# A change to a kernel

A Trainium2 kernel in raw Bass. Each change is traced through the code before it is run; then its result is given, and at the end why.

## The inputs

From the reference program:

~~~python
kernel_name = 'mk_decoder_postln_d2_seqx_r8_4d0361'
~~~

The reference program's inputs, by name, type and shape:

~~~text
x: float32 [4, 256, 128]
ctx_1024: float32 [4, 256, 128]
L0_attn_Wq: float32 [128, 1024]
L0_attn_bq: float32 [1024]
L0_attn_Wk: float32 [128, 1024]
L0_attn_bk: float32 [1024]
L0_attn_Wv: float32 [128, 1024]
L0_attn_bv: float32 [1024]
L0_attn_Wo: float32 [1024, 128]
L0_attn_bo: float32 [128]
L0_xattn_Wq: float32 [128, 1024]
L0_xattn_Wkv: float32 [128, 2048]
L0_xattn_Wo: float32 [1024, 128]
L0_xattn_null_kv: float32 [2, 64]
L0_xattn_q_scale: float32 [64]
L0_xattn_k_scale: float32 [64]
L0_xattn_ln_in_g: float32 [128]
L0_xattn_ln_in_b: float32 [128]
L0_xattn_ln_ctx_g: float32 [128]
L0_xattn_ln_ctx_b: float32 [128]
L0_xattn_ln_out_g: float32 [128]
L0_xattn_ln_out_b: float32 [128]
L0_ffn_ln1_g: float32 [128]
L0_ffn_ln1_b: float32 [128]
L0_ffn_ln2_g: float32 [128]
L0_ffn_ln2_b: float32 [128]
L0_ffn_Wq: float32 [128, 128]
L0_ffn_bq: float32 [128]
L0_ffn_Wk: float32 [128, 128]
L0_ffn_bk: float32 [128]
L0_ffn_Wv: float32 [128, 128]
L0_ffn_bv: float32 [128]
L0_ffn_Wp: float32 [128, 128]
L0_ffn_bp: float32 [128]
L0_ffn_gate_W: float32 [128, 8]
L0_ffn_gate_b: float32 [8]
L0_ffn_exp_W1: float32 [8, 128, 512]
L0_ffn_exp_b1: float32 [8, 512]
L0_ffn_exp_W2: float32 [8, 512, 128]
L0_ffn_exp_b2: float32 [8, 128]
L1_attn_Wq: float32 [128, 128]
L1_attn_bq: float32 [128]
L1_attn_Wk: float32 [128, 128]
L1_attn_bk: float32 [128]
L1_attn_Wv: float32 [128, 128]
L1_attn_bv: float32 [128]
L1_ffn_w1_w: float32 [512, 128]
L1_ffn_w1_s: float32 [512]
L1_ffn_w2_w: float32 [512, 128]
L1_ffn_w2_s: float32 [512]
L1_ffn_h1_w: float32 [512, 512]
L1_ffn_h1_s: float32 [512]
L1_ffn_h2_w: float32 [512, 512]
L1_ffn_h2_s: float32 [512]
L1_ffn_w3_w: float32 [128, 512]
L1_ffn_w3_s: float32 [128]
~~~

## The kernel

This version passes the check below. Parts that the changes do not touch are left out, as marked.

~~~python
from contextlib import ExitStack
import concourse.bass as bass
from concourse import mybir
F32 = mybir.dt.float32
BF16 = mybir.dt.bfloat16
I32 = mybir.dt.int32
U32 = mybir.dt.uint32
ALU = mybir.AluOpType
ACT = mybir.ActivationFunctionType
AX = mybir.AxisListType
B, S, D = 4, 256, 128
P = 128
NC = B * S // P
CB = S // P
H, A = 16, 64
PAIRS = H // 2
HD = D // H
# ... lines 18 to 20 left out
NORM_EPS = 1e-12
# ... lines 22 to 34 left out
class Chain:
    def __init__(self, eng, sem, base=0):
        self.eng, self.sem, self.base, self.n = eng, sem, base, 0
    def done(self, ins):
        self.n += 1
        ins.then_inc(self.sem, 1)
    def step(self, ins):
        self.done(ins)
        self.eng.wait_ge(self.sem, self.base + self.n)
def decoder(nc, t, upto=99):
    ctx = ExitStack()
    with ctx:
        wide = ctx.enter_context(ExitStack())
        scope = [ctx]
        def sb(name, shape, dt=F32):
            return scope[0].enter_context(nc.sbuf_tensor(name, shape, dt))
        def sem(name):
            return ctx.enter_context(nc.semaphore(name))
        RING = 4
        ring = ctx.enter_context(nc.psum_tensor("ring", [P, RING, 512], F32))
        ptb = ctx.enter_context(nc.psum_tensor("ptb", [P, CB, 512], F32))
        obank = ctx.enter_context(nc.psum_tensor("obank", [P, 512], F32))
        misc = ctx.enter_context(nc.psum_tensor("misc", [P, 512], F32))
        x_res = sb("x_res", [P, NC, D])
        ctx_tok = sb("ctx_tok", [P, NC, D])
        cols = sb("cols", [P, NCOLS])
        rows = sb("rows", [P, NROWS])
        ident = sb("ident", [P, P])
# ... lines 63 to 69 left out
        def col(name, i=0, lo=0, hi=P):
            o = COLS[name][0] + i
            return cols[lo:hi, o:o + 1]
        def row(name):
            o, w = ROWS[name]
            return rows[:, o:o + w]
        def rowb(name, n):
            return row(name).unsqueeze(1).broadcast_to([P, n, ROWS[name][1]])
        st = sb("st", [P, NC, 6])
        mv = sb("mv", [P, NC, 2])
        veps = sb("veps", [P, NC])
        rstd = sb("rstd", [P, NC])
        xn_all = sb("xn_all", [P, NC * P])
        hat = sb("hat", [P, NC, D])
        y = sb("y", [P, CB, D])
        y2 = sb("y2", [P, CB, D])
        scrap = sb("scrap", [P, 1])
        scope[0] = wide
        A_wq, A_wk, A_wv = sb("A_wq", [P, H * A]), sb("A_wk", [P, H * A]), sb("A_wv", [P, H * A])
        A_wo = sb("A_wo", [P, PAIRS, D])
        B_wq, B_wkv = sb("B_wq", [P, H * A]), sb("B_wkv", [P, 2 * H * A])
        B_wo = sb("B_wo", [P, PAIRS, D])
        xTa, cn_all = sb("xTa", [P, NC * P]), sb("cn_all", [P, NC * P])
        vtok = [sb(f"vtok{i}", [P, CB, H * A]) for i in range(2)]
        ktok = [sb(f"ktok{i}", [P, CB, H * A]) for i in range(2)]
        ksq = sb("ksq", [P, CB * H, A])
        kss, krn = sb("kss", [P, CB * H]), sb("krn", [P, CB * H])
        qT = [sb(f"qT{i}", [P, S]) for i in range(2)]
        qT_all = [sb(f"qT_all{i}", [P, PAIRS, S]) for i in range(2)]
        qsq = sb("qsq", [P, PAIRS, S])
        kz = [sb(f"kz{i}", [P, 2, S]) for i in range(2)]
        probs = [sb(f"probs{i}", [P, CB, 2, S]) for i in range(4)]
        probsT = [sb(f"probsT{i}", [P, 2, CB, S]) for i in range(2)]
        oT = [sb(f"oT{i}", [P, PAIRS, S]) for i in range(2)]
        ssn = sb("ssn", [P, 2, 8 * PAIRS])
        rqt = sb("rqt", [P, 4 * PAIRS])
        def stats(n):
            return sb(n, [P, 2, PAIRS, CB, 2])
        negmax, sums, rsum, prq, nrq, snr, mins, pn, pnarg = map(
            stats, ["negmax", "sums", "rsum", "prq", "nrq", "snr", "mins", "pn", "pnarg"])
        pnt, pnT = sb("pnt", [P, CB, H]), sb("pnT", [H, S])
        nqk, wnull, blk = sb("nqk", [P, 1]), sb("wnull", [P, H]), sb("blk", [P, 2])
        nvz, nvwo = sb("nvz", [P, PAIRS, H]), sb("nvwo", [H, D])
        nkr, nks = sb("nkr", [P, A]), sb("nks", [P, 1])
        wtmp = ksq[:, 0:H, :]
# ... lines 115 to 117 left out
        loadA, loadC, loadX = sem("loadA"), sem("loadC"), sem("loadX")
        loadW = {n: sem("load_" + n) for n in ("A_wq", "A_wk", "A_wv", "A_wo", "B_wq", "B_wkv", "B_wo")}
        def ln_stats(ch, src, n):
            for i in range(n):
                ins = nc.vector.bn_stats(st[:, i, :], src(i))
            ch.step(ins)
            for i in range(n):
                ins = nc.vector.bn_aggr(mv[:, i, :], st[:, i, :])
            return ins
        def ln_power(ch, n):
            ch.step(nc.gpsimd.tensor_tensor(veps[:, 0:n], mv[:, 0:n, 1], const[:, 1, 0:n], ALU.add))
            return nc.gpsimd.tensor_tensor(rstd[:, 0:n], veps[:, 0:n], half[:, 0:n], ALU.pow)
        TL = 3
        NP = 2 * B * PAIRS
# ... lines 132 to 148 stand in the diff
            else:
                extras[s0 + 17].append(("X", b, 0))
                dve_extras[s0 + 15].append(("xnorm", b))
                dve_extras[s0 + 16].append(("xhat", b))
            for c in range(CB):
                extras[s0 + 12 + c].append(("out", bb, c))
            dve_extras[s0 + 14].append(("apply", bb))
            if cross:
# ... lines 157 to 169 stand in the diff
                misc_at["pair", s] = len(misc_at)
# ... lines 171 to 185 stand in the diff
        var_ready, rstd_ready = sem("var_ready"), sem("rstd_ready")
        xhat_ready, c_hat_ready = sem("xhat_ready"), sem("c_hat_ready")
        cstat, crstd, chat = sem("cstat"), sem("crstd"), sem("chat")
        null_ss, null_pow, null_ready, consts_ready = sem("null_ss"), sem("null_pow"), sem("null_ready"), sem("consts_ready")
        wide_dve, wide_pool = sem("wide_dve"), sem("wide_pool")
        def ln_rstd(pool, ch, n):
            pool.wait_ge(var_ready, n + 1)
            ch.step(nc.gpsimd.tensor_tensor(lve[:, :], lmv[:, n % 2, :, 1], const[:, 1, 0:CB], ALU.add))
            nc.gpsimd.tensor_tensor(lrs[:, n % 2, :], lve[:, :], half[:, 0:CB], ALU.pow).then_inc(rstd_ready, 1)
            return n + 1
# ... lines 196 to 204 stand in the diff
                for dst, src in [(C_wq, "C_wq"), (C_wk, "C_wk"), (C_wv, "C_wv"), (C_wp, "C_wp"), (M_gw, "M_gw"), (M_b2, "M_b2")]:
# ... lines 206 to 219 stand in the diff
                        act.wait_ge(o_done, g + 1)
                        if bb >= 2 and q == 0:
                            act.wait_ge(misc_done, misc_at["out", bb - 2, CB - 1] + 1)
                        if bb < B:
                            nc.scalar.activation(oT[bb % 2][:, q, :], obank[:, 0:S], ACT.Identity, bias=col("A_bv", q)).then_inc(o_free, 1)
                        else:
                            nc.scalar.copy(oT[bb % 2][:, q, :], obank[:, 0:S]).then_inc(o_free, 1)
                    if s < NP:
                        q = s % PAIRS
                        act.wait_ge(misc_done, misc_at["pair", s] + 1)
                        if s >= 2:
                            act.wait_ge(ring_done, ring_at["S", s - 2, 1] + 1)
                        lo, hi = slice(0, A), slice(A, P)
                        if s < B * PAIRS:
                            nc.scalar.activation(qT[s % 2][:, :], misc[:, 0:S], ACT.Identity, bias=col("A_bq", q), scale=-float(A) ** -0.5)
                            nc.scalar.activation(kz[s % 2][lo, 0, :], misc[lo, S:2 * S], ACT.Identity, bias=col("A_bk", q, 0, A))
                            ins = nc.scalar.activation(kz[s % 2][hi, 1, :], misc[hi, S:2 * S], ACT.Identity, bias=col("A_bk", q, A, P))
                        else:
# ... lines 238 to 243 stand in the diff
                        i = bb % 2
                        act.wait_ge(max_ready, g + 1)
                        if g >= 4:
                            act.wait_ge(pt_done, g - 3)
                        if bb >= B:
                            nc.scalar.activation(pn[:, i, q, :, :], pnarg[:, i, q, :, :], ACT.Exp)
                        for c in range(CB):
                            for h in range(2):
                                ins = nc.scalar.activation(
                                    probs[g % 4][:, c, h, :], ring[:, ring_at["S", g, c] % RING, h * S:(h + 1) * S], ACT.Exp,
# ... lines 254 to 265 stand in the diff
                            nc.scalar.copy(vtok[b % 2][:, c, hf * 512:(hf + 1) * 512], src).then_inc(ring_free, 1)
                        elif kind == "K":
                            if b >= 1 and r == 0:
                                act.wait_ge(ksum_ready, b)
                            if b >= 2 and r == 0:
                                act.wait_ge(misc_done, misc_at["pair", PAIRS * (B + b - 1) - 1] + 1)
                            nc.scalar.activation(ksq[:, c * H + hf * 8:c * H + hf * 8 + 8, :].rearrange("p h a -> p (h a)"), src, ACT.Square)
# ... lines 273 to 290 stand in the diff
                    n = ring_at[key]
                    if n >= RING:
                        pe.wait_ge(ring_free, n - RING + 1)
                    return ring[:, n % RING, :]
# ... lines 295 to 307 stand in the diff
                            ins = nc.tensor.matmul(misc[:, S:2 * S], A_wk[:, q * P:(q + 1) * P], xb, start=True, stop=True)
                        else:
                            if q == 0:
                                pe.wait_ge(khat_ready, bb - B + 1)
                            for c in range(CB):
                                ins = nc.tensor.transpose(misc[:, c * P:(c + 1) * P], ktok[bb % 2][:, c, q * P:(q + 1) * P], ident[:, :])
                        ins.then_inc(misc_done, 1)
                    if 1 <= s <= NP:
                        g = s - 1
                        bb, q = g // PAIRS, g % PAIRS
                        pe.wait_ge(misc_free, misc_at["pair", g] + 1)
                        qs = qT[g % 2][:, :] if bb < B else qT_all[bb % 2][:, q, :]
# ... lines 320 to 387 stand in the diff
                                ins = nc.tensor.transpose(misc[0:H, c * P:(c + 1) * P], pnt[:, c, :], ident[:, :])
                            ins.then_inc(misc_done, 1)
                        elif kind == "out":
                            c = r
                            misc_bank(e)
                            pe.wait_ge(loadW["A_wo" if b < B else "B_wo"], 16)
                            pe.wait_ge(o_free, PAIRS * (b + 1))
# ... lines 395 to 408 left out
                        elif kind == "C":
                            misc_bank(e)
                            pe.wait_ge(chat, 4 * b + 4)
                            for i in range(4):
                                ins = nc.tensor.transpose(misc[:, i * P:(i + 1) * P], hat[:, 4 * b + i, :], ident[:, :])
                            ins.then_inc(misc_done, 1)
                        elif kind == "NV":
                            misc_bank(e)
                            pe.wait_ge(consts_ready, 3)
                            pe.wait_ge(loadW["B_wo"], 16)
# ... lines 419 to 424 stand in the diff
                dve.wait_ge(loadC, 16)
                nc.vector.tensor_scalar(cols[:, 0:PAIRS], cols[:, 0:PAIRS], -float(A) ** -0.5, None, ALU.mult).then_inc(consts_ready, 1)
                for i in range(2):
                    ins = nc.vector.memset(kz[i][:, :, :], 0.0)
                ins.then_inc(consts_ready, 1)
# ... lines 430 to 449 stand in the diff
                    for c in range(CB):
                        ins = nc.vector.bn_stats(lst[:, c, :], src[:, c, :])
                    ch.step(ins)
                    for c in range(CB):
                        ins = nc.vector.bn_aggr(lmv[:, i, c, :], lst[:, c, :])
                    ins.then_inc(var_ready, 1)
                    lns[0] += 1
                def ln_end(dst, src):
                    i = (lns[0] - 1) % 2
                    dve.wait_ge(rstd_ready, lns[0])
                    for c in range(CB):
                        ins = nc.vector.tensor_scalar(dst[:, c, :], src[:, c, :], lmv[:, i, c, 0:1], lrs[:, i, c:c + 1], ALU.subtract, ALU.mult)
                    return ins
                for s in range(STEPS):
# ... lines 464 to 470 left out
                    if 2 <= s <= NP + 1:
                        g = s - 2
                        bb, q = g // PAIRS, g % PAIRS
# ... lines 474 to 483 left out
                    if 1 <= s <= NP:
                        g = s - 1
                        bb, q = g // PAIRS, g % PAIRS
# ... lines 487 to 496 left out
                        if bb >= B:
                            if q == 0:
                                dve.wait_ge(rq_ready, bb - B + 1)
                            ch.step(ins)
                            ch.step(nc.vector.tensor_tensor(mins[:, i, q, :, :], mins[:, i, q, :, :], nulls(bb - B, q), ALU.min))
# ... lines 502 to 552 stand in the diff
                            if b < B:
                                nc.vector.tensor_tensor(y[:, r, :], misc[:, 0:D], x_res[:, CB * b + r, :], ALU.add).then_inc(misc_free, 1)
                            else:
                                nc.vector.tensor_copy(y[:, r, :], misc[:, 0:D]).then_inc(misc_free, 1)
                            if r == CB - 1:
                                dve.wait_ge(misc_free, misc_at[e] + 1)
                                ln_begin(y)
                        elif kind in ("X", "CX"):
                            gain, bias = ("B_in_g", "B_in_b") if kind == "X" else ("C_ln1_g", "C_ln1_b")
                            dve.wait_ge(misc_done, misc_at[e] + 1)
                            nc.vector.tensor_scalar(xn_all[:, b * S:(b + 1) * S], misc[:, 0:S], col(gain), col(bias), ALU.mult,
                                                    ALU.add).then_inc(misc_free, 1)
                        elif kind == "C":
                            dve.wait_ge(misc_done, misc_at[e] + 1)
                            nc.vector.tensor_scalar(cn_all[:, b * 512:(b + 1) * 512], misc[:, :], col("B_ctx_g"), col("B_ctx_b"), ALU.mult,
                                                    ALU.add).then_inc(misc_free, 1)
# ... lines 569 to 574 stand in the diff
                pool.wait_ge(cst, 1)
                nc.gpsimd.affine_select(out=ident[:, :], in_=ident[:, :], compare_op=ALU.not_equal, fill=1.0,
                                        base=0, pattern=[[-1, P]], channel_multiplier=1).then_inc(cst, 1)
                for k, value in enumerate(CONSTS):
                    nc.gpsimd.memset(const[:, k, :], value).then_inc(cst, 1)
                pool.wait_ge(cst, 2 + len(CONSTS))
                ch = Chain(pool, wide_pool)
                pool.wait_ge(cstat, 1)
                ln_power(ch, NC).then_inc(crstd, 1)
                pool.wait_ge(null_ss, 1)
                nc.gpsimd.tensor_tensor(nks[:, :], nks[:, :], half[:, 0:1], ALU.pow).then_inc(null_pow, 1)
# ... lines 586 to 588 left out
                nc.gpsimd.affine_select(out=hmask[:, :], in_=hmask[:, :], compare_op=ALU.is_ge, fill=0.0,
                                        base=HD - 1, pattern=[[HD, H]], channel_multiplier=-1)
                ch.step(nc.gpsimd.memset(causal[:, :], 0.0))
                nc.gpsimd.affine_select(out=causal[:, :], in_=causal[:, :], compare_op=ALU.is_ge, fill=MASKED,
                                        base=0, pattern=[[-1, P]], channel_multiplier=1)
# ... lines 594 to 599 stand in the diff
                            nc.gpsimd.tensor_tensor(krn[:, :], kss[:, :], half[:, 0:CB * H], ALU.pow).then_inc(krn_ready, 1)
                        elif kind == "qsum":
                            def flat(x):
                                return x[:, b % 2, :, :, :].rearrange("p a c h -> p (a c h)")
                            pool.wait_ge(qsum_ready, b + 1)
                            ch.step(nc.gpsimd.tensor_tensor(rqt[:, :], rqt[:, :], half[:, 0:4 * PAIRS], ALU.pow))
                            nc.gpsimd.tensor_tensor(flat(prq), rqt[:, :], const[:, 2, 0:4 * PAIRS], ALU.mult)
# ... lines 607 to 615 stand in the diff
        if upto > 1:
            G = 4
            NG = H // G
            NGR = B * NG
            CT = 2
# ... lines 621 to 624 left out
            loadF = sem("loadF")
# ... lines 626 to 650 left out
            for b in range(B):
                s0 = NG * b
# ... lines 653 to 664 left out
            with nc.Block() as block:
# ... lines 666 to 675 left out
                def _(pe):
                    pe.wait_ge(loadN, 96)
                    for s in range(FIRST, CSTEPS):
# ... lines 679 to 722 left out
                        for e in c_extras[s]:
# ... lines 724 to 726 left out
                            xb = xn_all[:, b * S:(b + 1) * S]
# ... lines 728 to 795 left out
                def _(dve):
                    ch = Chain(dve, c_dve_steps)
                    for s in range(FIRST, CSTEPS):
# ... lines 799 to 809 left out
                        for u, (heads, c) in enumerate(tiles):
# ... lines 811 to 816 left out
                            if CT <= s < NGR + CT:
# ... lines 818 to 822 left out
                                src = ptb[:, n % 2, :].rearrange("p (h q) -> p h q", q=P)
# ... lines 824 to 846 left out
                        for e in c_extras[s]:
# ... lines 848 to 850 left out
                            xb = x_res[:, CB * b:CB * b + CB, :]
# ... lines 852 to 953 left out
            with nc.Block() as block:
                @block.tensor
                def _(pe):
# ... lines 957 to 961 left out
                    for step in ORDER:
                        for f in before[step]:
# ... lines 964 to 968 left out
                            bank = xbank(f)
# ... lines 970 to 1026 left out
                        elif kind in ("hid1", "hid2"):
                            hf = u
                            w, src = (F_h1, f_a) if kind == "hid1" else (F_h2, f_b)
                            if i == 0:
                                pe.wait_ge(t_ring_free, t_ring_at[kind, hf, 0])
                            bank = t_bank((kind, hf, i))
# ... lines 1033 to 1094 left out
                def _(dve):
# ... lines 1096 to 1137 left out
                    def mix(hf):
# ... lines 1139 to 1144 left out
                        ss = ssum[:, i0:i1, :]
# ... lines 1146 to 1160 left out
                    for step in ORDER:
                        for f in before[step]:
                            kind, hf, i = f
                            xh = x_res[:, HT * hf:HT * hf + HT, :]
                            if f in x_at:
# ... lines 1166 to 1169 left out
                                bank = xbank(f)
# ... lines 1171 to 1295 left out
~~~

## The check

Each version is built for the chip and then run in the instruction-level simulator with its race detector on. The run must end, and the outputs must be finite and agree with the reference within bounds. A version can fail by a data race, a semaphore race, a deadlock, NaN or inf, wrong values, a read of memory that it has not written, or a refusal by the build. The simulator fills memory that was never written with NaN and refuses most reads of bytes that still belong to an earlier tile.

## Change 1, to the kernel above

~~~diff
--- before.py
+++ after.py
@@ -132,17 +132,18 @@
         STEPS = NP + 2 * TL + 8
         extras = {s: [] for s in range(STEPS)}
         dve_extras = {s: [] for s in range(STEPS)}
+        ssq_at = {}
         for bb in range(2 * B):
             s0, b, cross = PAIRS * bb, bb % B, bb >= B
             for r in range(4):
-                extras[s0 + r].append(("V", bb, r))
+                extras[s0 - 4 + r if bb else r].append(("V", bb, r))
                 if cross:
                     extras[s0 - 8 + r].append(("K", b, r))
-                    extras[s0 - 6 + r].append(("Q", b, r))
+                    extras[s0 - 7 + r].append(("Q", b, r))
+                    ssq_at[s0 - 5 + r] = (b, r)
             if cross:
                 dve_extras[s0 - 4].append(("ksum", b))
                 dve_extras[s0 - 2].append(("khat", b))
-                extras[s0 - 2].append(("ssq", b, 0))
                 dve_extras[s0 - 1].append(("qsum", b))
                 dve_extras[s0 + 10].append(("pnt", b))
                 extras[s0 + 11].append(("pnT", b, 0))
@@ -157,13 +158,16 @@
                 dve_extras[s0 + 15].append(("apply2", b))
                 dve_extras[s0 + 16].append(("cnorm", b))
                 dve_extras[s0 + 17].append(("chat", b))
-                extras[s0 + 17].append(("CX", b, 0))
-        extras[3].append(("C", 0, 0))
-        extras[4].append(("C", 1, 0))
-        extras[6].append(("NV", 0, 0))
-        dve_extras[5].append(("null_key", 0))
-        for s in range(STEPS):
-            extras[s].sort(key=lambda e: e[0] not in "VKQ")
+                extras[s0 + 18].append(("CX", b, 0))
+        dve_extras[5].append(("ctx_norm", 0))
+        dve_extras[6].append(("ctx_hat", 0))
+        extras[8].append(("C", 0, 0))
+        extras[9].append(("C", 1, 0))
+        dve_extras[8].append(("null_value", 0))
+        dve_extras[9].append(("null_key", 0))
+        extras[10].append(("NV", 0, 0))
+        misc_extras = {s: [e for e in extras[s] if e[0] not in ("V", "K", "Q")] for s in extras}
+        ring_extras = {s: [e for e in extras[s] if e[0] in ("V", "K", "Q")] for s in extras}
         ring_at, misc_at = {}, {}
         for s in range(STEPS):
             if s < NP:
@@ -171,15 +175,17 @@
             if 1 <= s <= NP:
                 for c in range(CB):
                     ring_at["S", s - 1, c] = len(ring_at)
-            for e in extras[s]:
-                at = ring_at if e[0] in ("V", "K", "Q") else misc_at
-                at[e] = len(at)
+            for e in misc_extras[s]:
+                misc_at[e] = len(misc_at)
+            for e in ring_extras[s]:
+                ring_at[e] = len(ring_at)
         def nulls(b, q):
             o = 4 * PAIRS + 4 * q
             return ssn[:, b % 2, o:o + 4].rearrange("p (c h) -> p c h", c=CB)
         cst, ring_done, ring_free = sem("cst"), sem("ring_done"), sem("ring_free")
         misc_done, misc_free = sem("misc_done"), sem("misc_free")
-        max_ready, norm_done = sem("max_ready"), sem("norm_done")
+        max_ready, norm_done, ssn_ready = sem("max_ready"), sem("norm_done"), sem("ssn_ready")
+        load_first = sem("load_first")
         pt_done, pt_free, o_done, o_free = sem("pt_done"), sem("pt_free"), sem("o_done"), sem("o_free")
         khat_ready, ksum_ready, krn_ready = sem("khat_ready"), sem("ksum_ready"), sem("krn_ready")
         qsum_ready, rq_ready, pnt_ready = sem("qsum_ready"), sem("rq_ready"), sem("pnt_ready")
@@ -196,9 +202,11 @@
         with nc.Block() as block:
             @block.sync
             def _(sp):
-                sp.dma_start(A_wq[:, :], t["A_wq"]).then_inc(loadW["A_wq"], 16)
-                sp.dma_start(xTa[:, :].rearrange("p (b s) -> p b s", b=B), t["xT"].rearrange("b p s -> p b s")).then_inc(loadX, 16)
+                sp.dma_start(xTa[:, 0:S], t["xT"][0]).then_inc(load_first, 16)
+                sp.dma_start(A_wq[:, 0:2 * P], t["A_wq"][:, 0:2 * P]).then_inc(load_first, 16)
+                sp.dma_start(A_wq[:, 2 * P:], t["A_wq"][:, 2 * P:]).then_inc(loadW["A_wq"], 16)
                 sp.dma_start(A_wv[:, :], t["A_wv"]).then_inc(loadW["A_wv"], 16)
+                sp.dma_start(xTa[:, S:].rearrange("p (b s) -> p b s", b=B - 1), t["xT"][1:B].rearrange("b p s -> p b s")).then_inc(loadX, 16)
                 sp.dma_start(x_res[:, :, :], t["x"].rearrange("(j p) d -> p j d", p=P)).then_inc(loadA, 16)
                 sp.dma_start(A_wo[:, :, :], t["A_wo"].rearrange("(a p) d -> p a d", p=P)).then_inc(loadW["A_wo"], 16)
                 sp.dma_start(B_wkv[:, :], t["B_wkv"]).then_inc(loadW["B_wkv"], 16)
@@ -206,14 +214,19 @@
                     sp.dma_start(dst[:, :], t[src]).then_inc(loadN, 16)
             @block.scalar
             def _(act):
+                act.dma_start(A_wk[:, 0:2 * P], t["A_wk"][:, 0:2 * P]).then_inc(load_first, 16)
                 act.dma_start(cols[:, :], t["cols"]).then_inc(loadC, 16)
-                act.dma_start(A_wk[:, :], t["A_wk"]).then_inc(loadW["A_wk"], 16)
+                act.dma_start(A_wk[:, 2 * P:], t["A_wk"][:, 2 * P:]).then_inc(loadW["A_wk"], 16)
                 act.dma_start(ctx_tok[:, :, :], t["ctx"].rearrange("(j p) d -> p j d", p=P)).then_inc(loadA, 16)
                 act.dma_start(rows[:, :], t["rows"].partition_broadcast(P)).then_inc(loadA, 16)
                 act.dma_start(B_wo[:, :, :], t["B_wo"].rearrange("(a p) d -> p a d", p=P)).then_inc(loadW["B_wo"], 16)
                 act.dma_start(B_wq[:, :], t["B_wq"]).then_inc(loadW["B_wq"], 16)
                 act.wait_ge(consts_ready, 2)
                 for s in range(STEPS):
+                    if s - 1 in ssq_at and ssq_at[s - 1][1] == 3:
+                        b = ssq_at[s - 1][0]
+                        act.wait_ge(o_done, s - TL - 1)
+                        nc.scalar.copy(ssn[:, b % 2, :], obank[:, S:S + 8 * PAIRS]).then_inc(ssn_ready, 1)
                     if TL + 2 <= s < NP + TL + 2:
                         g = s - TL - 2
                         bb, q = g // PAIRS, g % PAIRS
@@ -238,6 +251,10 @@
                             nc.scalar.copy(kz[s % 2][lo, 0, :], misc[lo, 0:S])
                             ins = nc.scalar.copy(kz[s % 2][hi, 1, :], misc[hi, 0:S])
                         ins.then_inc(misc_free, 1)
+                    for e in misc_extras[s]:
+                        if e[0] == "pnT":
+                            act.wait_ge(misc_done, misc_at[e] + 1)
+                            nc.scalar.copy(pnT[:, :], misc[0:H, 0:S]).then_inc(misc_free, 1)
                     if 1 <= s <= NP:
                         g = s - 1
                         bb, q = g // PAIRS, g % PAIRS
@@ -254,12 +271,11 @@
                                     bias=negmax[:, i, q, c, h:h + 1], scale=-1.0 if bb < B else nrq[:, i, q, c, h:h + 1],
                                     accum_out=sums[:, i, q, c, h:h + 1])
                             ins.then_inc(ring_free, 1)
-                    for e in extras[s]:
+                    for e in ring_extras[s]:
                         kind, b, r = e
-                        if kind in ("V", "K", "Q"):
-                            src = ring[:, ring_at[e] % RING, :]
-                            act.wait_ge(ring_done, ring_at[e] + 1)
-                            c, hf = r // 2, r % 2
+                        src = ring[:, ring_at[e] % RING, :]
+                        act.wait_ge(ring_done, ring_at[e] + 1)
+                        c, hf = r // 2, r % 2
                         if kind == "V":
                             if b >= 2 and r == 0:
                                 act.wait_ge(o_done, PAIRS * (b - 1))
@@ -273,18 +289,12 @@
                             nc.scalar.copy(ktok[b % 2][:, c, hf * 512:(hf + 1) * 512], src).then_inc(ring_free, 1)
                         elif kind == "Q":
                             if b >= 1 and r == 0:
-                                act.wait_ge(misc_done, misc_at["ssq", b - 1, 0] + 1)
+                                act.wait_ge(ssn_ready, b)
                             if b >= 2 and r == 0:
                                 act.wait_ge(ring_done, ring_at["S", PAIRS * (B + b - 1) - 1, 1] + 1)
                             a = src.rearrange("p (a s) -> p a s", a=2)
                             nc.scalar.activation(qsq[:, 2 * r:2 * r + 2, :], a, ACT.Square)
                             nc.scalar.activation(qT_all[b % 2][:, 2 * r:2 * r + 2, :], a, ACT.Copy, scale=nqk[:, 0:1]).then_inc(ring_free, 1)
-                        elif kind == "ssq":
-                            act.wait_ge(misc_done, misc_at[e] + 1)
-                            nc.scalar.copy(ssn[:, b % 2, :], misc[:, 0:8 * PAIRS]).then_inc(misc_free, 1)
-                        elif kind == "pnT":
-                            act.wait_ge(misc_done, misc_at[e] + 1)
-                            nc.scalar.copy(pnT[:, :], misc[0:H, 0:S]).then_inc(misc_free, 1)
             @block.tensor
             def _(pe):
                 def ring_bank(key):
@@ -295,13 +305,16 @@
                 def misc_bank(key):
                     if misc_at[key]:
                         pe.wait_ge(misc_free, misc_at[key])
-                pe.wait_ge(loadX, 16)
-                pe.wait_ge(loadW["A_wq"], 16)
-                pe.wait_ge(loadW["A_wk"], 16)
+                pe.wait_ge(load_first, 48)
                 for s in range(STEPS):
                     if s < NP:
                         bb, q = s // PAIRS, s % PAIRS
                         misc_bank(("pair", s))
+                        if s == 2:
+                            pe.wait_ge(loadW["A_wq"], 16)
+                            pe.wait_ge(loadW["A_wk"], 16)
+                        if s == PAIRS - 4:
+                            pe.wait_ge(loadX, 16)
                         if bb < B:
                             xb = xTa[:, bb * S:(bb + 1) * S]
                             nc.tensor.matmul(misc[:, 0:S], A_wq[:, q * P:(q + 1) * P], xb, start=True, stop=True)
@@ -320,68 +333,9 @@
                         for c in range(CB):
                             nc.tensor.matmul(ring_bank(("S", g, c)), qs[:, c * P:(c + 1) * P], kz[g % 2][:, :, :], start=True,
                                              stop=True).then_inc(ring_done, 1)
-                    if TL <= s < NP + TL:
-                        g = s - TL
-                        pe.wait_ge(norm_done, g + 1)
-                        if g >= 1:
-                            pe.wait_ge(pt_free, g)
-                        for c in range(CB):
-                            for k in range(4):
-                                ins = nc.tensor.transpose(ptb[:, c, k * P:(k + 1) * P],
-                                                          probs[g % 4][:, c, k // 2, (k % 2) * P:(k % 2 + 1) * P], ident[:, :])
-                        ins.then_inc(pt_done, 1)
-                    if TL < s <= NP + TL:
-                        g = s - TL - 1
-                        bb, q = g // PAIRS, g % PAIRS
-                        pe.wait_ge(pt_free, g + 1)
-                        pe.wait_ge(ring_free, ring_at["V", bb, 3] + 1)
-                        if g >= 1:
-                            pe.wait_ge(o_free, g)
-                        for kc in range(CB):
-                            for h in range(2):
-                                ins = nc.tensor.matmul(obank[h * A:(h + 1) * A, 0:S], vtok[bb % 2][:, kc, (2 * q + h) * A:(2 * q + h + 1) * A],
-                                                       probsT[g % 2][:, h, kc, :], start=kc == 0, stop=kc == CB - 1)
-                        ins.then_inc(o_done, 1)
-                    for e in extras[s]:
+                    for e in misc_extras[s]:
                         kind, b, r = e
-                        c, hf = r // 2, r % 2
-                        if kind == "V":
-                            pe.wait_ge(loadW["A_wv" if b < B else "B_wkv"], 16)
-                            j = (b % B) * CB + c
-                            src = (xTa if b < B else cn_all)[:, j * P:(j + 1) * P]
-                            w = A_wv[:, hf * 512:(hf + 1) * 512] if b < B else B_wkv[:, H * A + hf * 512:H * A + (hf + 1) * 512]
-                            nc.tensor.matmul(ring_bank(e), src, w, start=True, stop=True).then_inc(ring_done, 1)
-                        elif kind == "K":
-                            pe.wait_ge(loadW["B_wkv"], 16)
-                            j = b * CB + c
-                            if b == 0:
-                                pe.wait_ge(misc_free, misc_at["C", 1, 0] + 1)
-                            nc.tensor.matmul(ring_bank(e), cn_all[:, j * P:(j + 1) * P], B_wkv[:, hf * 512:(hf + 1) * 512], start=True,
-                                             stop=True).then_inc(ring_done, 1)
-                        elif kind == "Q":
-                            pe.wait_ge(loadW["B_wq"], 16)
-                            pe.wait_ge(misc_free, misc_at["X", b, 0] + 1)
-                            bank = ring_bank(e)
-                            for k in range(2):
-                                p = 2 * r + k
-                                ins = nc.tensor.matmul(bank[:, k * S:(k + 1) * S], B_wq[:, p * P:(p + 1) * P], xn_all[:, b * S:(b + 1) * S],
-                                                       start=True, stop=True)
-                            ins.then_inc(ring_done, 1)
-                        elif kind == "ssq":
-                            misc_bank(e)
-                            pe.wait_ge(ring_free, ring_at["Q", b, 3] + 1)
-                            pe.wait_ge(null_ready, 1)
-                            for p in range(PAIRS):
-                                for c in range(CB):
-                                    o = 4 * p + 2 * c
-                                    nc.tensor.matmul(misc[:, o:o + 2], qsq[:, p, c * P:(c + 1) * P], blk[:, :], start=True, stop=True)
-                            for c in range(CB):
-                                nullc = misc[:, 4 * PAIRS:8 * PAIRS].rearrange("p (a c h) -> p a c h", c=CB, h=2)[:, :, c, :]
-                                j = b * CB + c
-                                ins = nc.tensor.matmul(nullc, xn_all[:, j * P:(j + 1) * P], wnull[:, :].rearrange("p (a h) -> p a h", h=2),
-                                                       start=True, stop=True)
-                            ins.then_inc(misc_done, 1)
-                        elif kind == "pnT":
+                        if kind == "pnT":
                             misc_bank(e)
                             pe.wait_ge(pnt_ready, b + 1)
                             for c in range(CB):
@@ -419,6 +373,69 @@
                             for q in range(PAIRS):
                                 ins = nc.tensor.matmul(misc[0:H, 0:D], nvz[:, q, :], B_wo[:, q, :], start=q == 0, stop=q == PAIRS - 1)
                             ins.then_inc(misc_done, 1)
+                    if TL <= s < NP + TL:
+                        g = s - TL
+                        pe.wait_ge(norm_done, g + 1)
+                        if g >= 1:
+                            pe.wait_ge(pt_free, g)
+                        for c in range(CB):
+                            for k in range(4):
+                                ins = nc.tensor.transpose(ptb[:, c, k * P:(k + 1) * P],
+                                                          probs[g % 4][:, c, k // 2, (k % 2) * P:(k % 2 + 1) * P], ident[:, :])
+                        ins.then_inc(pt_done, 1)
+                    if TL < s <= NP + TL:
+                        g = s - TL - 1
+                        bb, q = g // PAIRS, g % PAIRS
+                        pe.wait_ge(pt_free, g + 1)
+                        pe.wait_ge(ring_free, ring_at["V", bb, 3] + 1)
+                        if g >= 1:
+                            pe.wait_ge(o_free, g)
+                        for kc in range(CB):
+                            for h in range(2):
+                                ins = nc.tensor.matmul(obank[h * A:(h + 1) * A, 0:S], vtok[bb % 2][:, kc, (2 * q + h) * A:(2 * q + h + 1) * A],
+                                                       probsT[g % 2][:, h, kc, :], start=kc == 0, stop=kc == CB - 1)
+                        if s in ssq_at:
+                            b, r = ssq_at[s]
+                            ss = obank[:, S:S + 8 * PAIRS]
+                            pe.wait_ge(ring_free, ring_at["Q", b, r] + 1)
+                            for p in (2 * r, 2 * r + 1):
+                                for c in range(CB):
+                                    o = 4 * p + 2 * c
+                                    nc.tensor.matmul(ss[:, o:o + 2], qsq[:, p, c * P:(c + 1) * P], blk[:, :], start=True, stop=True)
+                            if r == 0:
+                                pe.wait_ge(null_ready, 1)
+                                for c in range(CB):
+                                    nullc = ss[:, 4 * PAIRS:].rearrange("p (a c h) -> p a c h", c=CB, h=2)[:, :, c, :]
+                                    j = b * CB + c
+                                    nc.tensor.matmul(nullc, xn_all[:, j * P:(j + 1) * P], wnull[:, :].rearrange("p (a h) -> p a h", h=2),
+                                                     start=True, stop=True)
+                            ins = nc.tensor.matmul(ss[:, o:o + 2], qsq[:, p, c * P:(c + 1) * P], blk[:, :], start=True, stop=True)
+                        ins.then_inc(o_done, 1)
+                    for e in ring_extras[s]:
+                        kind, b, r = e
+                        c, hf = r // 2, r % 2
+                        if kind == "V":
+                            pe.wait_ge(loadW["A_wv" if b < B else "B_wkv"], 16)
+                            j = (b % B) * CB + c
+                            src = (xTa if b < B else cn_all)[:, j * P:(j + 1) * P]
+                            w = A_wv[:, hf * 512:(hf + 1) * 512] if b < B else B_wkv[:, H * A + hf * 512:H * A + (hf + 1) * 512]
+                            nc.tensor.matmul(ring_bank(e), src, w, start=True, stop=True).then_inc(ring_done, 1)
+                        elif kind == "K":
+                            pe.wait_ge(loadW["B_wkv"], 16)
+                            j = b * CB + c
+                            if b == 0:
+                                pe.wait_ge(misc_free, misc_at["C", 1, 0] + 1)
+                            nc.tensor.matmul(ring_bank(e), cn_all[:, j * P:(j + 1) * P], B_wkv[:, hf * 512:(hf + 1) * 512], start=True,
+                                             stop=True).then_inc(ring_done, 1)
+                        elif kind == "Q":
+                            pe.wait_ge(loadW["B_wq"], 16)
+                            pe.wait_ge(misc_free, misc_at["X", b, 0] + 1)
+                            bank = ring_bank(e)
+                            for k in range(2):
+                                p = 2 * r + k
+                                ins = nc.tensor.matmul(bank[:, k * S:(k + 1) * S], B_wq[:, p * P:(p + 1) * P], xn_all[:, b * S:(b + 1) * S],
+                                                       start=True, stop=True)
+                            ins.then_inc(ring_done, 1)
             @block.vector
             def _(dve):
                 ch = Chain(dve, wide_dve)
@@ -430,20 +447,6 @@
                 ch.step(nc.vector.memset(blk[:, :], 0.0))
                 nc.vector.memset(blk[0:A, 0:1], 1.0)
                 nc.vector.memset(blk[A:P, 1:2], 1.0)
-                ch.step(nc.vector.memset(nvz[:, :, :], 0.0))
-                flat = nvz[:, :, :].rearrange("p a h -> p (a h)")
-                n = (PAIRS - 1) * (H + 2) + 1
-                nc.vector.tensor_copy(flat[0:A, 0:n:H + 2], col("B_nv", 0, 0, A).broadcast_to([A, PAIRS]))
-                nc.vector.tensor_copy(flat[A:P, 1:1 + n:H + 2], col("B_nv", 0, A, P).broadcast_to([A, PAIRS])).then_inc(consts_ready, 1)
-                nc.vector.tensor_scalar(col("C_bq"), col("C_bq"), -float(HD) ** -0.5, None, ALU.mult)
-                nc.vector.scalar_tensor_tensor(nqk[:, :], col("B_qs"), -1.0, col("B_ks"), ALU.mult, ALU.mult)
-                dve.wait_ge(loadA, 48)
-                ln_stats(ch, lambda i: ctx_tok[:, i, :], NC).then_inc(cstat, 1)
-                ch.done(nc.vector.tensor_tensor(x_res[:, :, :], x_res[:, :, :], rowb("A_bo", NC), ALU.add))
-                dve.wait_ge(crstd, 1)
-                for i in range(NC):
-                    nc.vector.tensor_scalar(hat[:, i, :], ctx_tok[:, i, :], mv[:, i, 0:1], rstd[:, i:i + 1], ALU.subtract, ALU.mult)\
-                        .then_inc(chat, 1)
                 lns = [0]
                 def ln_begin(src):
                     i = lns[0] % 2
@@ -502,51 +505,7 @@
                             ch.step(nc.vector.tensor_tensor(negmax[:, i, q, :, :], mins[:, i, q, :, :], prq[:, i, q, :, :], ALU.mult))
                             ins = nc.vector.tensor_tensor(pnarg[:, i, q, :, :], negmax[:, i, q, :, :], snr[:, i, q, :, :], ALU.add)
                         ins.then_inc(max_ready, 1)
-                    for e in dve_extras[s]:
-                        kind, b = e
-                        xb = x_res[:, CB * (b % B):CB * (b % B) + CB, :]
-                        k3 = ktok[b % 2][:, :, :].rearrange("p c (h a) -> p (c h) a", a=A)
-                        if kind == "null_key":
-                            ch.step(nc.vector.tensor_tensor(nkr[:, :], row("B_nk"), row("B_nk"), ALU.mult))
-                            ch.step(nc.vector.tensor_reduce(nks[:, :], nkr[:, :], AX.X, ALU.add))
-                            nc.vector.tensor_scalar(nks[:, :], nks[:, :], NORM_EPS ** 2, None, ALU.max).then_inc(null_ss, 1)
-                            dve.wait_ge(null_pow, 1)
-                            dve.wait_ge(loadW["B_wq"], 16)
-                            ch.step(nc.vector.tensor_scalar(nkr[:, :], row("B_nk"), nks[:, 0:1], -1.0, ALU.mult, ALU.mult))
-                            ch.step(nc.vector.tensor_tensor(nkr[:, :], nkr[:, :], row("B_qsr"), ALU.mult))
-                            ch.step(nc.vector.tensor_tensor(nkr[:, :], nkr[:, :], row("B_ksr"), ALU.mult))
-                            ch.step(nc.vector.tensor_tensor(wtmp, B_wq[:, :].rearrange("p (h a) -> p h a", a=A),
-                                                            nkr[:, :].unsqueeze(1).broadcast_to([P, H, A]), ALU.mult))
-                            nc.vector.tensor_reduce(wnull[:, :], wtmp, AX.X, ALU.add).then_inc(null_ready, 1)
-                        elif kind == "ksum":
-                            dve.wait_ge(ring_free, ring_at["K", b, 3] + 1)
-                            ch.step(nc.vector.tensor_reduce(kss[:, :], ksq[:, :, :], AX.X, ALU.add))
-                            nc.vector.tensor_scalar(kss[:, :], kss[:, :], NORM_EPS ** 2, None, ALU.max).then_inc(ksum_ready, 1)
-                        elif kind == "khat":
-                            dve.wait_ge(krn_ready, b + 1)
-                            nc.vector.tensor_tensor(k3, k3, krn[:, :].unsqueeze(2).broadcast_to([P, CB * H, A]), ALU.mult).then_inc(khat_ready, 1)
-                        elif kind == "qsum":
-                            dve.wait_ge(misc_free, misc_at["ssq", b, 0] + 1)
-                            nc.vector.tensor_scalar(rqt[:, :], ssn[:, b % 2, 0:4 * PAIRS], NORM_EPS ** 2, None, ALU.max).then_inc(qsum_ready, 1)
-                        elif kind == "pnt":
-                            nc.vector.tensor_tensor(pnt[:, :, :].rearrange("p c (a h) -> p a c h", h=2), pn[:, b % 2, :, :, :],
-                                                    rsum[:, b % 2, :, :, :], ALU.mult).then_inc(pnt_ready, 1)
-                        elif kind == "apply":
-                            if b < B:
-                                ch.step(ln_end(xb, y))
-                            else:
-                                ch.step(ln_end(y2, y))
-                                ch.step(nc.vector.tensor_tensor(y2[:, :, :], y2[:, :, :], rowb("B_out_g", CB), ALU.mult))
-                                ch.step(nc.vector.tensor_tensor(y2[:, :, :], y2[:, :, :], rowb("B_out_b", CB), ALU.add))
-                                ch.step(nc.vector.tensor_tensor(y[:, :, :], y2[:, :, :], xb, ALU.add))
-                                ln_begin(y)
-                        elif kind == "apply2":
-                            ch.step(ln_end(xb, y))
-                        elif kind in ("xnorm", "cnorm"):
-                            ln_begin(xb)
-                        elif kind in ("xhat", "chat"):
-                            ln_end(y2, xb).then_inc(xhat_ready if kind == "xhat" else c_hat_ready, 1)
-                    for e in extras[s]:
+                    for e in misc_extras[s]:
                         kind, b, r = e
                         if kind == "out":
                             dve.wait_ge(misc_done, misc_at[e] + 1)
@@ -569,6 +528,67 @@
                         elif kind == "NV":
                             dve.wait_ge(misc_done, misc_at[e] + 1)
                             nc.vector.tensor_copy(nvwo[:, :], misc[0:H, 0:D]).then_inc(misc_free, 1)
+                    for e in dve_extras[s]:
+                        kind, b = e
+                        xb = x_res[:, CB * (b % B):CB * (b % B) + CB, :]
+                        k3 = ktok[b % 2][:, :, :].rearrange("p c (h a) -> p (c h) a", a=A)
+                        if kind == "ctx_norm":
+                            dve.wait_ge(loadA, 48)
+                            ln_stats(ch, lambda i: ctx_tok[:, i, :], NC).then_inc(cstat, 1)
+                            ch.step(nc.vector.tensor_tensor(x_res[:, :, :], x_res[:, :, :], rowb("A_bo", NC), ALU.add))
+                        elif kind == "ctx_hat":
+                            dve.wait_ge(crstd, 1)
+                            for i in range(NC):
+                                nc.vector.tensor_scalar(hat[:, i, :], ctx_tok[:, i, :], mv[:, i, 0:1], rstd[:, i:i + 1], ALU.subtract, ALU.mult)\
+                                    .then_inc(chat, 1)
+                        elif kind == "null_value":
+                            ch.step(nc.vector.memset(nvz[:, :, :], 0.0))
+                            flat = nvz[:, :, :].rearrange("p a h -> p (a h)")
+                            n = (PAIRS - 1) * (H + 2) + 1
+                            nc.vector.tensor_copy(flat[0:A, 0:n:H + 2], col("B_nv", 0, 0, A).broadcast_to([A, PAIRS]))
+                            nc.vector.tensor_copy(flat[A:P, 1:1 + n:H + 2], col("B_nv", 0, A, P).broadcast_to([A, PAIRS])).then_inc(consts_ready, 1)
+                            nc.vector.tensor_scalar(col("C_bq"), col("C_bq"), -float(HD) ** -0.5, None, ALU.mult)
+                            nc.vector.scalar_tensor_tensor(nqk[:, :], col("B_qs"), -1.0, col("B_ks"), ALU.mult, ALU.mult)
+                        elif kind == "null_key":
+                            ch.step(nc.vector.tensor_tensor(nkr[:, :], row("B_nk"), row("B_nk"), ALU.mult))
+                            ch.step(nc.vector.tensor_reduce(nks[:, :], nkr[:, :], AX.X, ALU.add))
+                            nc.vector.tensor_scalar(nks[:, :], nks[:, :], NORM_EPS ** 2, None, ALU.max).then_inc(null_ss, 1)
+                            dve.wait_ge(null_pow, 1)
+                            dve.wait_ge(loadW["B_wq"], 16)
+                            ch.step(nc.vector.tensor_scalar(nkr[:, :], row("B_nk"), nks[:, 0:1], -1.0, ALU.mult, ALU.mult))
+                            ch.step(nc.vector.tensor_tensor(nkr[:, :], nkr[:, :], row("B_qsr"), ALU.mult))
+                            ch.step(nc.vector.tensor_tensor(nkr[:, :], nkr[:, :], row("B_ksr"), ALU.mult))
+                            ch.step(nc.vector.tensor_tensor(wtmp, B_wq[:, :].rearrange("p (h a) -> p h a", a=A),
+                                                            nkr[:, :].unsqueeze(1).broadcast_to([P, H, A]), ALU.mult))
+                            nc.vector.tensor_reduce(wnull[:, :], wtmp, AX.X, ALU.add).then_inc(null_ready, 1)
+                        elif kind == "ksum":
+                            dve.wait_ge(ring_free, ring_at["K", b, 3] + 1)
+                            ch.step(nc.vector.tensor_reduce(kss[:, :], ksq[:, :, :], AX.X, ALU.add))
+                            nc.vector.tensor_scalar(kss[:, :], kss[:, :], NORM_EPS ** 2, None, ALU.max).then_inc(ksum_ready, 1)
+                        elif kind == "khat":
+                            dve.wait_ge(krn_ready, b + 1)
+                            nc.vector.tensor_tensor(k3, k3, krn[:, :].unsqueeze(2).broadcast_to([P, CB * H, A]), ALU.mult).then_inc(khat_ready, 1)
+                        elif kind == "qsum":
+                            dve.wait_ge(ssn_ready, b + 1)
+                            nc.vector.tensor_scalar(rqt[:, :], ssn[:, b % 2, 0:4 * PAIRS], NORM_EPS ** 2, None, ALU.max).then_inc(qsum_ready, 1)
+                        elif kind == "pnt":
+                            nc.vector.tensor_tensor(pnt[:, :, :].rearrange("p c (a h) -> p a c h", h=2), pn[:, b % 2, :, :, :],
+                                                    rsum[:, b % 2, :, :, :], ALU.mult).then_inc(pnt_ready, 1)
+                        elif kind == "apply":
+                            if b < B:
+                                ch.step(ln_end(xb, y))
+                            else:
+                                ch.step(ln_end(y2, y))
+                                ch.step(nc.vector.tensor_tensor(y2[:, :, :], y2[:, :, :], rowb("B_out_g", CB), ALU.mult))
+                                ch.step(nc.vector.tensor_tensor(y2[:, :, :], y2[:, :, :], rowb("B_out_b", CB), ALU.add))
+                                ch.step(nc.vector.tensor_tensor(y[:, :, :], y2[:, :, :], xb, ALU.add))
+                                ln_begin(y)
+                        elif kind == "apply2":
+                            ch.step(ln_end(xb, y))
+                        elif kind in ("xnorm", "cnorm"):
+                            ln_begin(xb)
+                        elif kind in ("xhat", "chat"):
+                            ln_end(y2, xb).then_inc(xhat_ready if kind == "xhat" else c_hat_ready, 1)
             @block.gpsimd
             def _(pool):
                 nc.gpsimd.memset(ident[:, :], 0.0).then_inc(cst, 1)
@@ -594,6 +614,9 @@
                 nc.gpsimd.tensor_copy(identb[:, :], ident[:, :])
                 lns = 0
                 for s in range(STEPS):
+                    for kind, b, r in misc_extras[s]:
+                        if kind == "out" and r == CB - 1:
+                            lns = ln_rstd(pool, ch, lns)
                     for kind, b in dve_extras[s]:
                         if kind == "ksum":
                             pool.wait_ge(ksum_ready, b + 1)
@@ -607,9 +630,6 @@
                             ch.step(nc.gpsimd.tensor_tensor(flat(nrq), rqt[:, :], const[:, 3, 0:4 * PAIRS], ALU.mult))
                             nc.gpsimd.tensor_tensor(flat(snr), flat(nrq), ssn[:, b % 2, 4 * PAIRS:], ALU.mult).then_inc(rq_ready, 1)
                         if kind in ("xnorm", "cnorm") or (kind == "apply" and b >= B):
-                            lns = ln_rstd(pool, ch, lns)
-                    for kind, b, r in extras[s]:
-                        if kind == "out" and r == CB - 1:
                             lns = ln_rstd(pool, ch, lns)
         wide.close()
         scope[0] = ctx
~~~

### Trace

**Step 1, the hunks in order.**
- Schedule: V moves to `s0 - 4 + r`, Q to `s0 - 7 + r`. The `ssq` event becomes the map `ssq_at`. CX moves to `s0 + 18`, C to 8 and 9, NV to 10. New DVE events are `ctx_norm` 5, `ctx_hat` 6 and `null_value` 8; `null_key` moves to 9. Extras split into `misc_extras` and `ring_extras`.
- Semaphores: `ssn_ready` and `load_first` are new.
- SP and ACT loads: xTa, A_wq and A_wk are split; `load_first` takes three DMAs.
- ACT: it copies `obank[:, S:S+64]` to `ssn`; the pnT copy moves ahead of the exp work.
- PE: start waits change, misc work precedes the ptb transposes, and ssq goes into obank.
- DVE: the prologue loses nvz, nqk, ctx stats and hat; misc extras precede `dve_extras`.
- Pool: `out` LN comes ahead of `dve_extras`.

**Step 2, loads.** `pe.wait_ge(load_first, 48)` is the sum of three DMAs of 16, so all must land. Pairs 0 and 1 read columns 0:256 of A_wq and A_wk. At s=2 the remaining halves are waited on. V of bb=0 (steps 0 to 3) reads xTa[:, 0:256], covered. V of bb=1 starts at step 4, where `if s == PAIRS - 4` waits on loadX first. Pair 8 comes later. This closes.

**Step 3, ring capacity.** V occupies residues 4 to 7, K 0 to 3, Q 1 to 4. A step adds at most two S entries and two extras, so four in a ring of four. Each entry therefore needs only entries of an earlier step freed. Step 28 has S, S, V, Q, and its Q needs the last entry of step 27. ACT frees step 27 without needing ring work of step 28. This closes.

**Step 4, vtok reuse.** For V of bb=2 at step 12, ACT waits `o_done` 8, which is g=7, issued on PE at step 7+4=11. For bb=7 at step 52 the wait is 48, g=47, PE step 51. Both precede the step, so there is neither overwrite nor deadlock.

**Step 5, ssq in obank.** Bytes: columns 256 to 319 of a 512-column bank, in bounds. Does `start=True` harm the accumulation in 0:S? The kc loop has finished before the ssq matmuls, and the Trainium skill's PSUM page says `first_mm` clears bits, not data. The next step's group clears bits only, so ss data from r=0 survives to r=3. The repeated last matmul overwrites the same two columns with the same values.

Bank conflict: PE waits `o_free` g before writing, and `o_done` is incremented on the last ssq matmul. For b=0, r=3 PE runs step 30, g=26, making o_done 27. ACT at s=31 waits 31-3-1=27 and copies. The oT copy of g=26 follows on ACT and increments o_free to 27, for which PE waits at step 31. The bank is never shared.

**Step 6, ssn and qsq lifetimes.** Q of b=1 starts at step 33 and waits `ssn_ready` 1, produced by ACT at step 31. qsum at DVE step 31 waits `ssn_ready` 1. `ssn[b%2]` is rewritten two batches on, after o_done counts that follow DVE's use through norm_done. `null_ready` comes from DVE step 9, long before PE step 27. This closes.

**Step 7, misc order.** Residues: pnT 3, out 4 and 5, X 1, CX 2; C 8 and 9 and NV 10 precede the first out at 12. No two share a step. PE `out` at s0+12 waits o_free of g=s0+7, given by ACT at the start of step s0+12 from PE step s0+11. CX of bb=7 is step 74, below STEPS=78. y2 is next written at s0+22, after CX at s0+18. These places do not hang.

**Step 8, LN counts.** Begins fall at residues 5, 6 (cross), 7 and 0, ends at 6, 7, 0 and 1, so begin and end alternate. Pool uses the same order, misc first, then dve. `x_res += A_bo` at step 5 precedes out at step 12 on the same queue.

**Step 9, what left with the DVE prologue.** The removed lines include `dve.wait_ge(crstd, 1)`, now inside `ctx_hat` at DVE step 6. Which orderings did it carry? `ident` is written by Pool: `memset(ident).then_inc(cst, 1)` and `affine_select(... ident ...).then_inc(cst, 1)`. Pool then waits `cst` for 2+len(CONSTS), and later increments `crstd`. Before the change, every DVE step, and so every `norm_done`, followed crstd, hence the ident writes.

**Step 10, first reader of ident now.** PE at s=3: `pe.wait_ge(norm_done, 1)`, g=0 so no pt_free wait, then `nc.tensor.transpose(ptb[...], probs[0]..., ident[:, :])`. The waits PE has passed are `load_first` 48, loadW for A_wq, A_wk and A_wv, misc_free, ring_free and norm_done. norm_done 1 comes from DVE step 2, four steps before DVE waits on crstd. DVE's printed waits up to there are loadC and its own chain.

ACT's waits are consts_ready 2, raised by DVE, and PE or DVE counts. Is `cst` waited on by PE? The PE text that runs from its start to this transpose is printed, and only Pool waits on cst. Could Pool reach PE another way? Its increments that other engines wait on are crstd (after cstat, DVE step 5), null_pow (after null_ss, step 9), and the later krn, rq and rstd. None precedes PE step 3. DVE lines 464 to 470, 474 to 483 and 487 to 496 are left out; only a cst wait there could close it, and none is shown.

PE steps 3, 4 and 5 thus read ident with no happens-before edge from Pool. The DMAs give Pool time in practice, so values would probably be right, but the engines are independent and synchronise only through semaphores, as the Trainium skill's architecture page states.

**Step 11, remaining moved work.** `C` reads hat after chat counts, which follow crstd, so that reader of ident is ordered. NV waits consts_ready 3, after nvz at DVE step 8. `nqk` is written at DVE step 8 and read by ACT at step 25 behind max_ready. Pool sitting on null_ss until DVE step 9 blocks nothing before rstd at step 13. wtmp in ksq is finished before ACT's K at step 24.

**Step 12, weighing.** The schedule, obank sharing and counts hold. The one fault found is the lost Pool-to-PE edge on `ident`, present on every schedule and visible to a race detector. The forecast is a data race between Pool's `affine_select` or `memset` on ident and PE's first ptb transposes. The remaining doubt lies in the unprinted DVE lines.

Verdict before the run: it fails with a data race (chance of passing: 12 in 100).

### Result

The version failed with a data race.

~~~text
RaceCondition: Single-core race (core 0)
READ(ident) without proper synchronization with prior op WRITE(ident) which is Pool instruction #7, but this READ is only synchronized with Pool instructions through #4.
Prior Instruction I-4695 :  PL TensorScalarAffineSelect out=[dt.float32@ident_set:[[128, 128], [1, 128]]] in=[R[Pool_val_1065353216_4696], dt.float32@ident_set:[[128, 128], [1, 128]]] base=0 pattern=[[-1, 128]] channel_multiplier=1 compare_op=AluOpType.not_equal fill_value=nan  update:S[cst]++1
Current Instruction I-1137 :  PE Matmult wait:S[norm_done]>=1 out=[dt.float32@ptb_set:[[1024, 128], [1, 128]]] in=[dt.float32@ident_set:[[128, 128], [1, 128]], dt.float32@probs0_set:[[1024, 128], [1, 128]]] start_tensor_calc=True stop_tensor_calc=True is_transpose=True tile_size=(128, 128) tile_position=(0, 0) 
~~~

## Trying a fix

Steps 9 and 10 found this fault: the PE transpose behind `norm_done>=1` reads `ident` ordered only after Pool #4, while Pool #7 is its `affine_select`. PE needs all `2 + len(CONSTS)` increments of `cst`; one wait at its start covers every transpose.

~~~diff
--- before.py
+++ after.py
@@ -307,4 +307,5 @@
                         pe.wait_ge(misc_free, misc_at[key])
                 pe.wait_ge(load_first, 48)
+                pe.wait_ge(cst, 2 + len(CONSTS))
                 for s in range(STEPS):
                     if s < NP:
~~~

Both writes of `ident` now precede every PE transpose. Pool makes these increments without waiting for PE, so no cycle arises, and counting the constant memsets avoids a semaphore race with them. The rest of the moved work recounts cleanly. What remains is a second fault that this race hid, chiefly in left-out DVE lines or in the shared `obank`; passing is the likelier outcome. Chance of passing: 82 in 100.

The patched version passed the check.

The run confirms the missing edge to `ident`; the patched version was not run on a chip. The wait cures the fault but orders more than it must. "PE needs all `2 + len(CONSTS)` increments" is false: the first two cover both writes of `ident`. Nor would counting two race with the constant memsets, whose increments follow in Pool's order. The wait also holds the early matmuls, which do not read `ident`, until Pool has written its constants; `pe.wait_ge(cst, 2)` before the first transpose would not.

## Why change 1 failed

The deciding rule is from the skill's architecture page: engines run in parallel and synchronise only through semaphores. Before the change, `dve.wait_ge(crstd, 1)` in the DVE prologue carried Pool's `cst` wait, and through it the `ident` writes, into the first `norm_done`. A chip could read an unfinished identity too. The input loads probably give Pool time, but nothing guarantees it (not run).

The trace in hindsight. Steps 9 and 10 decided it: the `crstd` wait that left the prologue, then the first reader of `ident`. Step 2 misnames "the remaining halves": `A_wq[:, 2 * P:]` and `A_wk[:, 2 * P:]` are 768 of 1024 columns, three quarters, which leaves its conclusion standing. Step 10 undercounts in "PE steps 3, 4 and 5 thus read ident with no happens-before edge". By its own schedule, `norm_done` 4 comes from DVE step 5, before the `crstd` wait of step 6, so PE step 6 is exposed as well. `norm_done` 5, for PE step 7, likely comes from DVE step 6 ahead of that step's `dve_extras`, so it would carry no `crstd` either; whether `pt_free` orders PE step 7 depends on left-out DVE lines. That recount leans on left-out DVE lines, as step 10 did openly; the message settles that they hold no wait covering `ident` for the first read. The pass of the patched version leaves the remaining schedule, ring and semaphore closures without a reported fault in the simulator.

To carry over. When a wait moves from an engine's prologue into a later loop step, list every buffer whose writes it ordered transitively, constants such as an identity included, and find each one's first reader on the other engines.
